# A change to a kernel

A Trainium2 kernel in raw Bass. Each change is traced through the code before it is run; then its result is given, and at the end why.

## The inputs

The reference program's inputs, by name, type and shape:

~~~text
x: float32 [64, 64, 128]
ctx_1024: float32 [64, 64, 128]
g_xattn: float32 [2]
g_ffn: float32 [2]
L0_xattn_Wq: float32 [128, 128]
L0_xattn_Wk: float32 [128, 128]
L0_xattn_Wv: float32 [128, 128]
L0_xattn_Wo: float32 [128, 128]
L0_ffn_ln1_w: float32 [2, 128]
L0_ffn_ln1_b: float32 [2, 128]
L0_ffn_ln2_w: float32 [2, 128]
L0_ffn_ln2_b: float32 [2, 128]
L0_ffn_wq: float32 [2, 128, 128]
L0_ffn_wk: float32 [2, 128, 128]
L0_ffn_wv: float32 [2, 128, 128]
L0_ffn_wo: float32 [2, 128, 128]
L0_ffn_bq: float32 [2, 128]
L0_ffn_bk: float32 [2, 128]
L0_ffn_bv: float32 [2, 128]
L0_ffn_bo: float32 [2, 128]
L0_ffn_gate_w: float32 [2, 128, 8]
L0_ffn_gate_b: float32 [2, 8]
L0_ffn_e_w1: float32 [2, 8, 128, 512]
L0_ffn_e_b1: float32 [2, 8, 512]
L0_ffn_e_w2: float32 [2, 8, 512, 128]
L0_ffn_e_b2: float32 [2, 8, 128]
L1_xattn_Wi_w: float32 [8, 384]
L1_xattn_Wi_b: float32 [8]
L1_xattn_Wf_w: float32 [8, 384]
L1_xattn_Wf_b: float32 [8]
L1_xattn_gn_w: float32 [128]
L1_xattn_gn_b: float32 [128]
L1_ffn_weight_int8: int8 [128, 128]
L1_ffn_weight_scale: float32 [128, 1]
L1_ffn_bias: float32 [128]
~~~

## The kernel

This version passes the check below. Parts that the changes do not touch are left out, as marked.

~~~python
from contextlib import ExitStack
import concourse.bass as bass
from concourse import mybir
P = 128
NSEQ, SEQ, D = 64, 64, 128
TOK = NSEQ * SEQ
NT = TOK // P
SPT = P // SEQ
HEADS, HD = 16, 8
MH, MHD = 8, 16
NE, DFF = 8, 512
CH = DFF // P
BLK = 512
NB = TOK // BLK
SUB = BLK // P
LAYERS = 2
EPS = 1e-5
NEG = -1e30
MAGIC = 12582912.0
ROW0_PAIRS = 3.0
F32 = mybir.dt.float32
BF16 = mybir.dt.bfloat16
# ... lines 23 to 25 left out
ALU = mybir.AluOpType
ACT = mybir.ActivationFunctionType
AXX = mybir.AxisListType.X
def seen(eng, sem, value):
    if isinstance(value, int) and value <= 0:
        return
    eng.wait_ge(sem, value)
def capped(value, most):
    return min(value, most) if isinstance(value, int) else value
def arrived(t, par, each):
    return (t - par) * (each // 2) + each
def pipeline(eng, steps, n=NT):
    last = max(lag for lag, _ in steps)
    head = (last + 2) // 2 * 2
    for i in range(head):
        for lag, fn in steps:
            if i - lag >= 0:
                fn(i - lag, (i - lag) % 2)
    with eng.Fori(head // 2, n // 2, 1) as pair:
        i0 = pair * 2
        for u in range(2):
            for lag, fn in steps:
                fn(i0 + (u - lag), (u - lag) % 2)
    for i in range(n, n + last):
        for lag, fn in steps:
            if i - lag < n:
                fn(i - lag, (i - lag) % 2)
def build(nc, A, out):
    with ExitStack() as ctx:
        def sb(name, shape, dt=F32):
            return ctx.enter_context(nc.sbuf_tensor(name, shape, dt))
        def psum(name, cols):
            return ctx.enter_context(nc.psum_tensor(name, [P, cols], F32))
        def sem(name):
            return ctx.enter_context(nc.semaphore(name))
        def tile(buf, t):
            return buf[:, bass.ds(t * P, P)]
# ... lines 63 to 118 left out
        vbd = sb("vbd", [P, 2, SPT, HEADS, HD + 1])
# ... lines 120 to 123 left out
        probs = work[:, 2048:4096].rearrange("p (b n) -> p b n", b=2)
# ... lines 125 to 178 left out
        ps_v = psum("ps_v", 512)
# ... lines 180 to 190 left out
        S = {n: sem(n) for n in names.split()}
# ... lines 192 to 194 left out
        CROSS, NORM0, SELF0, PRE0, SELF1, PRE1, MLSTM, NORM1 = (k * NT for k in range(8))
        ATT = {"x": 0, 0: NT, 1: 2 * NT, "m": 3 * NT}
        TB = {"x": 0, 0: NT, "p0": 2 * NT, 1: 3 * NT, "p1": 4 * NT, "m": 5 * NT}
        UPD = {"x": 0, 0: NT, 1: 2 * NT, "add": 3 * NT, "m": 3 * NT + 1}
# ... lines 199 to 202 left out
        CONSTS = []
        block = ctx.enter_context(nc.Block())
        ROUTE_EXP = 12
        ROUTE_LINKS = (ROUTE_EXP + 5, ROUTE_EXP + 6)
        B2_LINKS = 7 + SUB
        GN_LINKS = 11
        def ROUTE_AT(l, k):
            return sum(ROUTE_LINKS[:l]) + k
        q8ps = ps_x[:, :].bitcast(BF16)[:, 0:P]
        def vec(kind, l):
            c = 2 * kind + l
            return vec_t[:, c:c + 1]
        def b1col(l, e, c):
            k = 14 + (l * NE + e) * CH + c
            return vec_t[:, k:k + 1]
# ... lines 218 to 223 left out
        for name, at in row_loads:
            ap = A[name]
            n = 1
            for s_ in ap.shape:
                n *= s_
            flat = ap.rearrange("a b -> (b a)") if len(ap.shape) == 2 else ap
            small_loads.append((rows[0:1, at:at + n], flat.rearrange("(a n) -> a n", a=1)))
        small_loads.append((rows[0:1, R_GB1:R_GB1 + 8], A["L0_ffn_gate_b"][1:2, :]))
# ... lines 232 to 246 left out
        N_WLOADS = len(small_loads)
        @block.sync
        def _(sp):
            sp.dma_start(x_res[:, :].rearrange("p (t d) -> p t d", d=D), x_v).then_inc(S["x_loaded"], 16)
            for dst, src in small_loads[:N_WLOADS // 2]:
                sp.dma_start(dst, src).then_inc(S["weights_loaded"], 16)
            def ctx_load(base):
                def fn(t, par):
                    if base:
                        seen(sp, S["vb16_ready"], t - 1)
                    else:
                        seen(sp, S["ctx_used"], t - 1)
                    sp.dma_start(ctx_in[:, par, :], ctx_v[bass.ds(t, 1), :, :].rearrange("a p d -> p (a d)")
                                 ).then_inc(ctx_loaded[par], 16)
                    if base:
                        for g in range(2):
                            sp.dma_start(ctx_dup[g * SEQ:(g + 1) * SEQ, par, :, :],
                                         ctxd_v[bass.ds(t, 1), :, :, :].rearrange("a i s d -> i (a s) d")
                                         ).then_inc(dup_loaded[par], 16)
                return fn
            def expert_load(l):
                if l:
                    sp.wait_ge(S["yexp_ready"], NB * NE)
                sp.dma_start(w1[:, :, :], A["L0_ffn_e_w1"][l, :, :, :].rearrange("e d f -> d e f")
                             ).then_inc(S["ffn_w_loaded"], 16)
                sp.dma_start(w2[:, :, :, :], A["L0_ffn_e_w2"][l, :, :, :].rearrange("e (c p) d -> p e c d", p=P)
                             ).then_inc(S["ffn_w_loaded"], 16)
                for r in range(3):
                    sp.dma_start(b2src[r:r + 1, :, :], A["L0_ffn_e_b2"][l:l + 1, :, :]
                                 ).then_inc(S["ffn_w_loaded"], 16)
            pipeline(sp, [(0, ctx_load(0))])
            expert_load(0)
            expert_load(1)
            pipeline(sp, [(0, ctx_load(NT))])
            def store(t, par):
                sp.wait_ge(S["o3_ready"], t + 1)
                sp.dma_start(out_v[bass.ds(t, 1), :, :].rearrange("a p d -> p (a d)"), o3[:, par, :]
                             ).then_inc(out_stored[par], 16)
            pipeline(sp, [(0, store)])
            for par in range(2):
                sp.wait_ge(out_stored[par], 16 * (NT // 2))
        @block.gpsimd
        def _(pool):
            n = [0]
            def fresh(ins):
                n[0] += 1
                ins.then_inc(S["pool_const"], 1)
                pool.wait_ge(S["pool_const"], n[0])
            def select(ap, pattern, base, mult, cmp=ALU.is_ge, fill=0.0):
                fresh(pool.affine_select(out=ap, in_=ap, compare_op=cmp, fill=fill, base=base,
                                         pattern=pattern, channel_multiplier=mult))
# ... lines 298 to 303 left out
            fresh(pool.memset(mhalf[:, :], -0.5))
            for buf, hh, hd in ((kmask, 8, HD), (kmask4, 4, MHD)):
                for half in range(2):
                    part = buf[half * 64:(half + 1) * 64, :, :]
                    fresh(pool.memset(part, 1.0))
                    select(part, [[-hd, hh], [0, P]], 0, 1)
                    select(part, [[hd, hh], [0, P]], hd - 1, -1)
            for buf, hd in ((vmask, HD), (vmask16, MHD)):
                v = buf[:, :, :].rearrange("p (n g) d -> p n g d", g=2)
                fresh(pool.memset(buf[:, :, :], 0.0))
                for half in range(2):
                    fresh(pool.memset(v[half * 64:(half + 1) * 64, :, half, :], 1.0))
            fresh(pool.memset(vbd[:, :, :, :, :], 1.0))
            fresh(pool.memset(vbd16[:, :, :, :, :], 1.0))
            for buf, nh, hd in ((vbd, HEADS, HD), (vbd16, MH, MHD)):
                for half in range(2):
                    for par in range(2):
# ... lines 321 to 336 left out
            fresh(pool.memset(row3[:, :], 0.0))
            select(row3[:, :], [[-1, 3]], 0, 1, ALU.not_equal, 1.0)
            fresh(pool.iota(iota8[:, :, :], pattern=[[0, NT], [1, NE]], base=0, channel_multiplier=0,
                            allow_small_or_imprecise_dtypes=True))
            fresh(pool.iota(pair_int[:, :], pattern=[[1, SPT], [0, SEQ]], base=1, channel_multiplier=1))
            fresh(pool.memset(seq_tile[:, :, :], 1.0))
            select(seq_tile[:, :, :], [[-2, NT], [0, NE]], 0, 1)
            select(seq_tile[:, :, :], [[2, NT], [0, NE]], 1, -1)
            CONSTS.append(n[0])
            def rstd_step(base):
                def fn(t, par):
                    pool.wait_ge(S["vare_ready"], base + t + 1)
                    pool.tensor_tensor(rstd[:, par:par + 1], vare[:, par:par + 1], mhalf[:, 0:1], ALU.pow
                                       ).then_inc(S["rstd_ready"], 1)
                return fn
            def kbd_step(base):
                def fn(t, par):
                    pool.wait_ge(S["qk_ready"], base + t + 1)
                    seen(pool, S["scores_ready"], base + t - 1)
                    pool.tensor_tensor(kbd[:, par, :, :], kts[:, par:par + 1, :].to_broadcast([P, 8, P]),
                                       kmask[:, :, :], ALU.mult).then_inc(S["kbd_ready"], 1)
                return fn
            def ht_step(base):
                def fn(t, par):
                    pool.wait_ge(S["xts_ready"], TB[base] + t + 1)
                    pool.tensor_copy(tile(h_t, t), xts[:, par, :]).then_inc(S["ht_stored"], 1)
                return fn
            pipeline(pool, [(0, rstd_step(CROSS)), (1, kbd_step(ATT["x"]))])
            pipeline(pool, [(0, rstd_step(NORM0))])
            for l in range(LAYERS):
                pipeline(pool, [(0, rstd_step((SELF0, SELF1)[l])), (1, kbd_step(ATT[l]))])
                if l:
                    pool.wait_ge(S["yexp_ready"], NB * NE)
                pipeline(pool, [(0, rstd_step((PRE0, PRE1)[l])), (1, ht_step(f"p{l}"))])
            def kbd16_step(t, par):
                pool.wait_ge(S["xts_ready"], TB["m"] + t + 1)
                seen(pool, S["scores_ready"], ATT["m"] + t - 1)
                pool.tensor_tensor(kbd[:, par, 0:4, :], cts[:, par:par + 1, :].to_broadcast([P, 4, P]),
                                   kmask4[:, :, :], ALU.mult).then_inc(S["kbd_ready"], 1)
            def vbd16_step(t, par):
                pool.wait_ge(dup_loaded[par], arrived(t, par, 32))
                seen(pool, S["o_ready"], ATT["m"] + t - 1)
                pool.tensor_tensor(vbd16[:, par, :, :, 0:MHD].rearrange("p s h d -> p (s h) d"),
                                   ctx_dup[:, par, :, :].rearrange("p s (h d) -> p (s h) d", d=MHD),
                                   vmask16[:, :, :], ALU.mult).then_inc(S["vb16_ready"], 1)
            def adiag_step(t, par):
                pool.wait_ge(S["avec_ready"], t + 1)
                seen(pool, S["a_ready"], t - 1)
                pool.tensor_tensor(adiag[:, par, :, :], avec[:, par, :].unsqueeze(2).to_broadcast([P, MH, SEQ]),
                                   delta[:, :, :], ALU.mult).then_inc(S["adiag_ready"], 1)
            def grstd_step(t, par):
                pool.wait_ge(S["gve_ready"], t + 1)
                pool.tensor_tensor(grstd[:, par, :], gve[:, par, :], mhalf[:, 0:MH], ALU.pow
                                   ).then_inc(S["grstd_ready"], 1)
            def ybias_step(t, par):
                pool.wait_ge(S["yn_ready"], t + 1)
                seen(pool, S["x_updated"], UPD["m"] + t - 1)
                pool.tensor_tensor(ysq[:, par, :], yn[:, par, :], rowb[:, R_GNB:R_GNB + D], ALU.add
                                   ).then_inc(S["yb_ready"], 1)
            pipeline(pool, [(0, rstd_step(MLSTM)), (2, adiag_step), (1, kbd16_step), (2, vbd16_step),
                            (4, grstd_step), (4, ybias_step)])
            pipeline(pool, [(0, rstd_step(NORM1))])
            def o2_step(t, par):
                pool.wait_ge(S["o1_ready"], t + 1)
                seen(pool, S["o3_ready"], t - 1)
                pool.tensor_tensor(o2[:, par, :], o1[:, par, :], rowb[:, R_B1:R_B1 + D], ALU.add
                                   ).then_inc(S["o2_ready"], 1)
            pipeline(pool, [(0, o2_step)])
        @block.scalar
        def _(act):
            for dst, src in small_loads[N_WLOADS // 2:]:
                act.dma_start(dst, src).then_inc(S["weights_loaded"], 16)
            k = [0]
            def copied(dst, src):
                k[0] += 1
                act.wait_ge(S["setup_t"], k[0])
                nc.scalar.copy(dst, src).then_inc(S["setup_copied"], 1)
            copied(wx[:, :, :].rearrange("p a d -> p (a d)"), ps_s[:, 0:4 * D])
            copied(vec_t[:, :], ps_t[:, 0:78])
# ... lines 416 to 420 left out
            nc.scalar.activation(tg[:, :], rowb[:, R_G:R_G + 4], ACT.Tanh).then_inc(S["setup_copied"], 1)
            def evac_t(base, l, vk, both):
                def fn(t, par):
                    act.wait_ge(S["xt_ready"], TB[base] + t + 1)
                    if base in ("x", 0, 1):
                        seen(act, S["proj_ready"], ATT[base] + t - 1)
                    elif base == "m":
                        seen(act, S["scores_ready"], ATT["m"] + t - 1)
                        seen(act, S["gates_ps"], t - 1)
                        seen(act, S["kbd_ready"], ATT["m"] + t - 1)
                    else:
                        seen(act, S["ht_stored"], int(base[1]) * NT + t - 1)
                        if base == "p0":
                            seen(act, S["logits_ps"], t - 1)
                    if vk is None:
                        i = nc.scalar.copy(xts[:, par, :], ps_x[:, 0:P])
                    else:
                        i = nc.scalar.activation(xts[:, par, :], ps_x[:, 0:P], ACT.Identity,
                                                 bias=vec(vk + 1, l), scale=vec(vk, l))
                    if both:
                        i = nc.scalar.copy(cts[:, par, :], ps_x[:, P:2 * P])
                    i.then_inc(S["xts_ready"], 1)
                return fn
            def evac_qk(base, l):
                def fn(t, par):
                    act.wait_ge(S["proj_ready"], ATT[base] + t + 1)
                    seen(act, S["scores_ready"], ATT[base] + t - 1)
                    seen(act, S["kbd_ready"], ATT[base] + t - 1)
                    if l is None:
                        nc.scalar.copy(qts[:, par, :], ps_a[:, 0:P])
                        i = nc.scalar.copy(kts[:, par, :], ps_a[:, P:2 * P])
                    else:
                        nc.scalar.activation(qts[:, par, :], ps_a[:, 0:P], ACT.Identity, bias=vec(4, l))
                        i = nc.scalar.activation(kts[:, par, :], ps_a[:, P:2 * P], ACT.Identity, bias=vec(5, l))
                    i.then_inc(S["qk_ready"], 1)
                return fn
            def exp_step(base):
                def fn(t, par):
                    act.wait_ge(S["shifted_ready"], ATT[base] + t + 1)
                    seen(act, S["pt_ready"], ATT[base] + t - 1)
                    nc.scalar.activation(probs[:, par, :], shifted[:, par, :], ACT.Exp, scale=HD ** -0.5
                                         ).then_inc(S["probs_ready"], 1)
                return fn
            def evac_pt(base, width):
                def fn(t, par):
                    act.wait_ge(S["pt_ready"], ATT[base] + t + 1)
                    seen(act, S["o_ready"], ATT[base] + t - 1)
                    nc.scalar.copy(probs_t[:, par, 0:width], ps_t[:, 0:width]).then_inc(S["pts_ready"], 1)
                return fn
            def evac_yt(base, l):
                def fn(t, par):
                    act.wait_ge(S["yt_ready"], ATT[base] + t + 1)
                    seen(act, S["outp_ready"], ATT[base] + t - 1)
                    if l is None:
                        i = nc.scalar.copy(yts[:, par, :], ps_a[:, 0:P])
                    else:
                        i = nc.scalar.activation(yts[:, par, :], ps_a[:, 0:P], ACT.Identity, bias=vec(6, l))
                    i.then_inc(S["yts_ready"], 1)
                return fn
            def attention(base, l):
                pipeline(act, [(3, evac_pt(base, 1024)), (1, evac_t(base, l, None if l is None else 0, l is None)),
                               (1, evac_qk(base, l)), (2, exp_step(base)), (3, evac_yt(base, l))])
            def gelu_block(l):
                def fn(b, par):
                    for e in range(NE):
                        for c in range(CH):
                            k = c + 1 + e * CH
                            act.wait_ge(S["hid_ready"], l * NB * NE * CH + b * (NE * CH) + k)
                            if c == 0:
                                seen(act, S["yexp_ready"], l * NB * NE + b * NE + (e - 1))
                            nc.scalar.activation(gel[:, e % 2, c, :], (ps_s, ps_t)[c // 2][:, (c % 2) * BLK:(c % 2 + 1) * BLK],
                                                 ACT.Gelu, bias=b1col(l, e, c)).then_inc(S["gelu_ready"], 1)
                return fn
            attention("x", None)
            for l in range(LAYERS):
                attention(l, l)
                pipeline(act, [(1, evac_t(f"p{l}", l, 2, False))])
                act.wait_ge(S["route_link"], ROUTE_AT(l, ROUTE_EXP))
                nr = (P, NSEQ)[l]
                nt = (NT, 1)[l]
                nc.scalar.activation(e21[0:nr, 0:nt], e21[0:nr, 0:nt], ACT.Exp).then_inc(S["route_exp"], 1)
                fn = gelu_block(l)
                fn(0, 0)
                with act.Fori(1, NB, 1) as b:
                    fn(b, 0)
            def gate_exp(t, par):
                act.wait_ge(S["nabs_ready"], t + 1)
                nc.scalar.activation(gexp[:, par, :], gtmp[:, par, :], ACT.Exp).then_inc(S["gexp_ready"], 1)
                act.wait_ge(S["gexp_ready"], t + 1)
                nc.scalar.activation(gln[:, par, :], gexp[:, par, :], ACT.Ln, bias=1.0).then_inc(S["gln_ready"], 1)
            def decay_exp(t, par):
                act.wait_ge(S["shifted_ready"], ATT["m"] + t + 1)
                seen(act, S["ctil_ready"], t - 1)
                nc.scalar.activation(probs[:, par, 0:512], shifted[:, par, 0:512], ACT.Exp).then_inc(S["d_ready"], 1)
                act.wait_ge(S["negmd_ready"], t + 1)
                seen(act, S["yn_ready"], t - 1)
                nc.scalar.activation(emd[:, par, :], negmd[:, par, :], ACT.Exp).then_inc(S["emd_ready"], 1)
            pipeline(act, [(4, evac_pt("m", 512)), (1, evac_t("m", None, None, True)), (2, gate_exp), (3, decay_exp)])
            act.wait_ge(S["amrow_ps"], 1)
            nc.scalar.copy(amrow[:, :], ps_a[0:1, 0:P]).then_inc(S["amrow_done"], 1)
            def evac_q8(t, par):
                act.wait_ge(S["q8t_ps"], t + 1)
                seen(act, S["acc8_ready"], t - 1)
                nc.scalar.copy(q8t[:, par, :], q8ps[:, :]).then_inc(S["q8t_ready"], 1)
            pipeline(act, [(1, evac_q8)])
        @block.tensor
        def _(pe):
            pe.wait_ge(S["pool_const"], CONSTS[0])
            pe.wait_ge(S["weights_loaded"], 16 * N_WLOADS)
            def mm(o, a, b, start=True, stop=True):
                return nc.tensor.matmul(o, a, b, start=start, stop=stop, skip_group_check=True)
# ... lines 532 to 535 left out
            for k in range(3):
                i = nc.tensor.transpose(ps_o[:, k * 16:(k + 1) * 16], wg_raw[:, k, :], ident[0:16, 0:16])
            i.then_inc(S["setup_t"], 1)
            mm(ps_a[:, 0:512], ones_row[:, :], rows[:, 0:512]).then_inc(S["setup_t"], 1)
            mm(ps_v[:, 0:12], ones_row[:, :], rows[:, 512:524]).then_inc(S["setup_t"], 1)
            pe.wait_ge(S["dve_setup"], 1)
            nc.tensor.transpose(ps_x[:, 0:P], w8f[:, :], ident[:, :]).then_inc(S["setup_t"], 1)
            pe.wait_ge(S["setup_copied"], 7)
            def ctx_transpose(base, before):
                def fn(t, par):
                    seen(pe, S["xts_ready"], TB[base] + t)
                    pe.wait_ge(ctx_loaded[par], (8 * NT if base == "m" else 0) + arrived(t, par, 16))
                    if not isinstance(t, int):
                        before(t)
                    nc.tensor.transpose(ps_x[:, P:2 * P], ctx_in[:, par, :], ident[:, :]).then_inc(S["ctx_used"], 1)
                return fn
            def transposes(base, nbase):
                def fn(t, par):
                    pe.wait_ge(S["xn_ready"], nbase + t + 1)
                    seen(pe, S["xts_ready"], TB[base] + t)
                    nc.tensor.transpose(ps_x[:, 0:P], xn[:, par, :], ident[:, :]).then_inc(S["xt_ready"], 1)
                return fn
            def project(base, l):
                w = (lambda k: wx[:, k, :]) if l is None else (lambda k: wself[:, l, k, :])
                def fn(t, par):
                    kv = cts if l is None else xts
                    pe.wait_ge(S["xts_ready"], TB[base] + t + 1)
                    seen(pe, S["yts_ready"], ATT[base] + t - 2)
                    seen(pe, S["qk_ready"], ATT[base] + t)
                    mm(ps_a[:, 0:P], w(0), xts[:, par, :])
                    mm(ps_a[:, P:2 * P], w(1), kv[:, par, :])
                    seen(pe, S["x_updated"], UPD[base] + t - 2)
                    seen(pe, S["vbd_ready"], ATT[base] + t)
                    for s in range(SPT):
                        for g in range(2):
                            i = mm(ps_v[g * SEQ:(g + 1) * SEQ, s * D:(s + 1) * D],
                                   kv[:, par, s * SEQ:(s + 1) * SEQ], w(2))
                    i.then_inc(S["proj_ready"], 1)
                return fn
            def scores_need(base, t):
                pe.wait_ge(S["qk_ready"], ATT[base] + t + 1)
                pe.wait_ge(S["kbd_ready"], ATT[base] + t + 1)
                seen(pe, S["shifted_ready"], ATT[base] + t)
            def scores(base, masked):
                def fn(t, par):
                    if masked or isinstance(t, int):
                        scores_need(base, t)
                    if masked:
                        for r in range(2):
                            mm(ps_s3[:, r, :], identb[:, :], causal[:, :, :].rearrange("p a b -> p (a b)"),
                               True, False)
                    for s in range(SPT):
                        for r in range(2):
                            i = mm(ps_s3[s * 64:(s + 1) * 64, r, :],
                                   qts[r * 64:(r + 1) * 64, par, s * SEQ:(s + 1) * SEQ],
                                   kbd[r * 64:(r + 1) * 64, par, :, s * SEQ:(s + 1) * SEQ], not masked, True)
                    i.then_inc(S["scores_ready"], 1)
                return fn
            def transpose_probs(base, n, src):
                def fn(t, par):
                    if base == "m":
                        pe.wait_ge(S["ctil_ready"], t + 1)
                    else:
                        pe.wait_ge(S["probs_ready"], ATT[base] + t + 1)
                    seen(pe, S["pts_ready"], ATT[base] + t)
                    for j in range(n):
                        i = nc.tensor.transpose(ps_t[:, j * P:(j + 1) * P], src[:, par, j * P:(j + 1) * P], ident[:, :])
                    i.then_inc(S["pt_ready"], 1)
                return fn
            def weigh(base, buf, nh, hd):
                def fn(t, par):
                    pe.wait_ge(S["pts_ready"], ATT[base] + t + 1)
                    if base == "m":
                        pe.wait_ge(S["vb16_ready"], t + 1)
                        seen(pe, S["y_ready"], ATT[base] + t)
                    else:
                        pe.wait_ge(S["vbd_ready"], ATT[base] + t + 1)
                        seen(pe, S["y_ready"], ATT[base] + t)
                    o = ps_o[:, 0:SPT * nh * (hd + 1)].rearrange("p (s n) -> p s n", s=SPT)
                    for j in range(nh // 2):
                        a = 2 * j * (hd + 1)
                        i = mm(o[:, :, a:a + 2 * (hd + 1)], probs_t[:, par, j * P:(j + 1) * P],
                               buf[:, par, :, 2 * j:2 * j + 2, :].rearrange("p s h d -> p s (h d)"))
                    i.then_inc(S["o_ready"], 1)
                return fn
            def transpose_y(base):
                def fn(t, par):
                    pe.wait_ge(S["y_ready"], ATT[base] + t + 1)
                    pe.wait_ge(S["qk_ready"], ATT[base] + capped(t + 3, NT))
                    nc.tensor.transpose(ps_a[:, 0:P], y[:, par, :], ident[:, :]).then_inc(S["yt_ready"], 1)
                return fn
            def out_project(base, l):
                def fn(t, par):
                    pe.wait_ge(S["yts_ready"], ATT[base] + t + 1)
                    pe.wait_ge(S["vbd_ready"], ATT[base] + capped(t + 3, NT))
                    if l is None:
                        i = mm(ps_v[:, 0:D], yts[:, par, :], wx[:, 3, :])
                    else:
                        mm(ps_v[:, 0:D], yts[:, par, :], wself[:, l, 3, :], True, False)
                        i = mm(ps_v[:, 0:D], ones_row[:, :], rows[:, R_BO + l * D:R_BO + (l + 1) * D], False, True)
                    i.then_inc(S["outp_ready"], 1)
                return fn
            def attention(base, l, nbase):
                early = [] if l is not None else [(1, ctx_transpose(base, lambda t: scores_need(base, t - 1)))]
                pipeline(pe, early + [(2, scores(base, l is not None)), (1, transposes(base, nbase)),
                              (3, weigh(base, vbd, HEADS, HD)), (1, project(base, l)),
                              (2, transpose_probs(base, HEADS // 2, probs)), (3, transpose_y(base)),
                              (3, out_project(base, l))])
            def logits_step(t, par):
                pe.wait_ge(S["xts_ready"], TB["p0"] + t + 1)
                seen(pe, S["logits_sb"], t)
                mm(ps_a[:, 0:NE], xts[:, par, :], gatew[:, 0, :], True, False)
                mm(ps_a[:, 0:NE], ones_row[:, :], rows[:, R_GB0:R_GB0 + NE], False, True
                   ).then_inc(S["logits_ps"], 1)
            def expert_block(l):
                def hidden(b, e):
                    for c in range(CH):
                        seen(pe, S["gelu_ready"], l * NB * NE * CH + b * (NE * CH) + (e - 1) * CH + c + 1)
                        mm((ps_s, ps_t)[c // 2][:, (c % 2) * BLK:(c % 2 + 1) * BLK], w1[:, e, c * P:(c + 1) * P],
                           h_t[:, bass.ds(b * BLK, BLK)]).then_inc(S["hid_ready"], 1)
                def second(b, e):
                    bank = (ps_o, ps_v)[e % 2]
                    seen(pe, S["acc_ready"], l * NB * NE + b * NE + (e - 1))
                    mm(bank[:, :], ones3[:, :], b2rows[:, e, :, :].rearrange("p s d -> p (s d)"), True, False)
                    for c in range(CH):
                        pe.wait_ge(S["gelu_ready"], l * NB * NE * CH + b * (NE * CH) + e * CH + c + 1)
                        for s in range(SUB):
                            i = mm(bank[:, s * D:(s + 1) * D], gel[:, e % 2, c, s * P:(s + 1) * P],
                                   w2[:, e, c, :], False, c == CH - 1)
                    i.then_inc(S["yexp_ready"], 1)
                def fn(b, par):
                    hidden(b, 0)
                    for e in range(NE):
                        if e + 1 < NE:
                            hidden(b, e + 1)
                        second(b, e)
                return fn
            attention("x", None, CROSS)
            for l in range(LAYERS):
                attention(l, l, (SELF0, SELF1)[l])
                steps = [(1, transposes(f"p{l}", (PRE0, PRE1)[l]))]
                if l == 0:
                    steps.append((1, logits_step))
                pipeline(pe, steps)
                if l == 1:
                    pe.wait_ge(S["hmean_ready"], 1)
# ... lines 682 to 693 left out
            def gates_step(t, par):
                pe.wait_ge(S["xts_ready"], TB["m"] + t + 1)
                seen(pe, S["csum_sb"], t)
                for k, a in enumerate((xts, cts, cts)):
                    mm(ps_a[:, 0:16], a[:, par, :], wg_t[:, k, :], k == 0, False)
                mm(ps_a[:, 0:16], ones_row[:, :], rows[:, R_GI:R_GI + 16], False, True).then_inc(S["gates_ps"], 1)
            def csum_step(t, par):
                pe.wait_ge(S["lsig_ready"], t + 1)
                mm(ps_a[:, 16:24], block_tri[:, :], lsig[:, par, :]).then_inc(S["csum_ps"], 1)
            def decay_step(t, par):
                pe.wait_ge(S["adiag_ready"], t + 1)
                seen(pe, S["shifted_ready"], ATT["m"] + t)
                mm(ps_t[:, 512:1024], identb[:, :], causal[:, :, :].rearrange("p a b -> p (a b)"), True, False)
                mm(ps_t[:, 512:1024], block_ones[:, :], adiag[:, par, :, :].rearrange("p a b -> p (a b)"),
                   False, True).then_inc(S["a_ready"], 1)
            def scores16_need(t):
                pe.wait_ge(S["kbd_ready"], ATT["m"] + t + 1)
                seen(pe, S["ctil_ready"], t)
            def scores16(t, par):
                if isinstance(t, int):
                    scores16_need(t)
                for s in range(SPT):
                    for r in range(2):
                        i = mm(ps_s3[s * 64:(s + 1) * 64, r, 0:4 * SEQ],
                               xts[r * 64:(r + 1) * 64, par, s * SEQ:(s + 1) * SEQ],
                               kbd[r * 64:(r + 1) * 64, par, 0:4, s * SEQ:(s + 1) * SEQ])
                i.then_inc(S["scores_ready"], 1)
            pipeline(pe, [(3, decay_step), (1, ctx_transpose("m", lambda t: scores16_need(t - 2))), (3, scores16),
                          (1, transposes("m", MLSTM)),
                          (4, weigh("m", vbd16, MH, MHD)), (2, csum_step), (1, gates_step),
                          (3, transpose_probs("m", MH // 2, ctil))])
            pe.wait_ge(S["amax_ready"], 1)
# ... lines 726 to 728 left out
            def q8_transpose(t, par):
                pe.wait_ge(S["q8_ready"], t + 1)
                seen(pe, S["q8t_ready"], t)
                nc.tensor.transpose(q8ps[:, :], q8[:, par, :], identb[:, :]).then_inc(S["q8t_ps"], 1)
            def q8_product(t, par):
                pe.wait_ge(S["q8t_ready"], t + 1)
                seen(pe, S["o1_ready"], t)
                mm(ps_o[:, 0:D], q8t[:, par, :], w8t[:, :]).then_inc(S["acc8_ready"], 1)
            pipeline(pe, [(1, q8_transpose), (2, q8_product)])
        @block.vector
        def _(dve):
            V = nc.vector
            dve.wait_ge(S["weights_loaded"], 16 * N_WLOADS)
            V.tensor_copy(w8f[:, :], w8[:, :].bitcast(I8)).then_inc(S["dve_setup"], 1)
            dve.wait_ge(S["setup_copied"], 7)
            V.tensor_scalar(coef[:, 0:1], tg[:, 0:1], ROW0_PAIRS, None, ALU.mult).then_inc(S["dve_setup"], 1)
            V.tensor_scalar(rowb[:, 0:2 * D], rowb[:, 0:2 * D], tg[:, 1:2], None, ALU.mult).then_inc(S["dve_setup"], 1)
            dve.wait_ge(S["dve_setup"], 3)
            dve.wait_ge(S["x_loaded"], 16)
            dve.wait_ge(S["pool_const"], CONSTS[0])
            V.tensor_scalar(pair_int[:, :], pair_int[:, :], 1, None, ALU.bitwise_and).then_inc(S["dve_setup"], 1)
            dve.wait_ge(S["dve_setup"], 4)
            V.tensor_copy(pair_sel[:, :], pair_int[:, :]).then_inc(S["dve_setup"], 1)
            def sums_step(src):
                def fn(t, par):
                    V.bn_stats(stats[:, par, :], tile(src, t)).then_inc(S["bn_done"], 1)
                return fn
            def stats_step(base):
                def fn(t, par):
                    if isinstance(t, int):
                        dve.wait_ge(S["bn_done"], base + t + 1)
                    V.bn_aggr(mv[:, par, :], stats[:, par, :]).then_inc(S["stats_ready"], 1)
                    dve.wait_ge(S["stats_ready"], base + t + 1)
                    V.tensor_scalar(vare[:, par:par + 1], mv[:, par, 1:2], EPS, None, ALU.add
                                    ).then_inc(S["vare_ready"], 1)
                return fn
            def norm_step(src, base, tb):
                def fn(t, par):
                    dve.wait_ge(S["bn_done"], base + capped(t + 2, NT))
                    dve.wait_ge(S["rstd_ready"], base + t + 1)
                    seen(dve, S["xt_ready"], TB[tb] + t - 1)
                    V.tensor_scalar(xn[:, par, :], tile(src, t), mv[:, par, 0:1], rstd[:, par:par + 1],
                                    ALU.subtract, ALU.mult).then_inc(S["xn_ready"], 1)
                return fn
            def vbd_step(base):
                def fn(t, par):
                    dve.wait_ge(S["proj_ready"], ATT[base] + t + 1)
                    seen(dve, S["o_ready"], ATT[base] + t - 1)
                    V.tensor_tensor(vbd[:, par, :, :, 0:HD].rearrange("p s h d -> p (s h) d"),
                                    ps_v[:, 0:2 * D].rearrange("p (n d) -> p n d", d=HD), vmask[:, :, :],
                                    ALU.mult).then_inc(S["vbd_ready"], 1)
                return fn
            def shift_step(base):
                def fn(t, par):
                    dve.wait_ge(S["scores_ready"], ATT[base] + t + 1)
                    s3 = ps_s[:, :].rearrange("p (h k) -> p h k", k=SEQ)
                    V.tensor_reduce(rowmax[:, par, :], s3, AXX, ALU.max).then_inc(S["max_ready"], 1)
                    dve.wait_ge(S["max_ready"], ATT[base] + t + 1)
                    seen(dve, S["probs_ready"], ATT[base] + t - 1)
                    V.tensor_tensor(shifted[:, par, :].rearrange("p (h k) -> p h k", k=SEQ), s3,
                                    rowmax[:, par, :].unsqueeze(2).to_broadcast([P, HEADS, SEQ]), ALU.subtract
                                    ).then_inc(S["shifted_ready"], 1)
                return fn
            def y_step(base):
                def fn(t, par):
                    dve.wait_ge(S["o_ready"], ATT[base] + t + 1)
                    seen(dve, S["yt_ready"], ATT[base] + t - 1)
                    o = ps_o[:, 0:SPT * HEADS * (HD + 1)].rearrange("p (s h d) -> p s h d", s=SPT, h=HEADS)
                    for s in range(SPT):
                        r = slice(64 * s, 64 * s + 64)
                        i = V.reciprocal(recip[r, par, :].unsqueeze(2), o[r, s, :, HD:HD + 1])
                    i.then_inc(S["recip_ready"], 1)
                    dve.wait_ge(S["recip_ready"], ATT[base] + t + 1)
                    for s in range(SPT):
                        r = slice(64 * s, 64 * s + 64)
                        i = V.tensor_tensor(y[r, par, :].rearrange("p (h d) -> p h d", d=HD), o[r, s, :, 0:HD],
                                            recip[r, par, :].unsqueeze(2).to_broadcast([64, HEADS, HD]), ALU.mult)
                    i.then_inc(S["y_ready"], 1)
                return fn
            def add_step(base, dst, scale):
                def fn(t, par):
                    dve.wait_ge(S["outp_ready"], ATT[base] + t + 1)
                    V.scalar_tensor_tensor(tile(dst, t), ps_v[:, 0:D], scale, tile(dst, t), ALU.mult, ALU.add
                                           ).then_inc(S["x_updated"], 1)
                return fn
            def attention(base, src, nbase, scale):
                pipeline(dve, [(0, sums_step(src)), (1, norm_step(src, nbase, base)), (0, stats_step(nbase)), (2, shift_step(base)),
                               (3, y_step(base)), (1, vbd_step(base)), (3, add_step(base, src, scale))])
            def plain_norm(src, dst, base, upd):
                def fn(t, par):
                    dve.wait_ge(S["bn_done"], base + capped(t + 2, NT))
                    dve.wait_ge(S["rstd_ready"], base + t + 1)
                    V.tensor_scalar(tile(dst, t), tile(src, t), mv[:, par, 0:1], rstd[:, par:par + 1],
                                    ALU.subtract, ALU.mult).then_inc(S["xn_ready"], 1)
                dve.wait_ge(S["x_updated"], upd)
                pipeline(dve, [(0, sums_step(src)), (1, fn), (0, stats_step(base))])
                dve.wait_ge(S["xn_ready"], base + NT)
            def best_two(rows_, n, l):
                k = [ROUTE_AT(l, 0)]
                def link(i):
                    k[0] += 1
                    i.then_inc(S["route_link"], 1)
                    dve.wait_ge(S["route_link"], k[0])
                r = slice(0, rows_)
                lg, c1, c2 = logits[r, 0:n, :], cw[r, 0:n, :], oneh[r, 0:n, :]
                def wide(v):
                    return v[r, 0:n].unsqueeze(2).to_broadcast([rows_, n, NE])
                def first_best(best, hot):
                    link(V.tensor_reduce(best[r, 0:n], lg, AXX, ALU.max))
                    link(V.tensor_tensor(hot, lg, wide(best), ALU.is_equal))
                    link(V.scalar_tensor_tensor(cand[r, 0:n, :], hot, -float(NE), iota8[r, 0:n, :], ALU.mult, ALU.add))
                    link(V.tensor_reduce(first[r, 0:n], cand[r, 0:n, :], AXX, ALU.min))
                    link(V.tensor_tensor(hot, cand[r, 0:n, :], wide(first), ALU.is_equal))
                first_best(best1, c1)
                link(V.scalar_tensor_tensor(lg, c1, NEG, lg, ALU.mult, ALU.add))
                first_best(best2, c2)
                link(V.tensor_tensor(e21[r, 0:n], best2[r, 0:n], best1[r, 0:n], ALU.subtract))
                dve.wait_ge(S["route_exp"], l + 1)
                link(V.tensor_scalar(tw2[r, 0:n], e21[r, 0:n], 1.0, None, ALU.add))
                link(V.reciprocal(tw1[r, 0:n], tw2[r, 0:n]))
                link(V.tensor_tensor(tw2[r, 0:n], e21[r, 0:n], tw1[r, 0:n], ALU.mult))
# ... lines 850 to 852 left out
                if l == 0:
                    i.then_inc(S["route_done"], 1)
                else:
                    link(i)
                assert k[0] == ROUTE_AT(l, ROUTE_LINKS[l])
            def top_step(t, par):
                dve.wait_ge(S["logits_ps"], t + 1)
                V.tensor_copy(logits[:, bass.ds(t, 1), :], ps_a[:, 0:NE].unsqueeze(1)).then_inc(S["logits_sb"], 1)
            def split_b2(l):
                k = [B2_LINKS * l]
                def link(i):
                    k[0] += 1
                    i.then_inc(S["rs_link"], 1)
                    dve.wait_ge(S["rs_link"], k[0])
# ... lines 867 to 870 left out
                link(V.tensor_tensor(b2lo[:, :, :], b2a[:, :, :], b2mid[:, :, :], ALU.subtract))
                link(V.tensor_scalar(b2a[:, :, :], b2hi[:, :, :], row3[:, 0:1], None, ALU.mult))
                link(V.scalar_tensor_tensor(b2a[:, :, :], b2mid[:, :, :], row3[:, 1:2], b2a[:, :, :], ALU.mult, ALU.add))
                link(V.scalar_tensor_tensor(b2a[:, :, :], b2lo[:, :, :], row3[:, 2:3], b2a[:, :, :], ALU.mult, ALU.add))
# ... lines 875 to 877 left out
            def weigh_experts(l):
                def fn(b, par):
                    for e in range(NE):
                        bank = (ps_o, ps_v)[e % 2]
                        dve.wait_ge(S["yexp_ready"], l * NB * NE + b * NE + (e + 1))
                        seen(dve, S["acc_ready"], l * NB * NE + b * NE + e)
                        for s in range(SUB):
                            t = b * SUB + s
                            i = V.scalar_tensor_tensor(tile(inner, t), bank[:, s * D:(s + 1) * D],
                                                       cw[:, bass.ds(t, 1), e], tile(inner, t), ALU.mult, ALU.add)
                        i.then_inc(S["acc_ready"], 1)
                return fn
            attention("x", x_res, CROSS, coef[:, 0:1])
            plain_norm(x_res, inner, NORM0, UPD["x"] + NT)
            for l in range(LAYERS):
                attention(l, inner, (SELF0, SELF1)[l], 1.0)
                dve.wait_ge(S["x_updated"], UPD[l] + NT)
                nb_ = (PRE0, PRE1)[l]
                steps = [(0, sums_step(inner)), (1, norm_step(inner, nb_, f"p{l}")), (0, stats_step(nb_))]
                if l == 0:
                    steps.append((1, top_step))
                pipeline(dve, steps)
                if l == 0:
                    dve.wait_ge(S["logits_sb"], NT)
                    split_b2(0)
                    best_two(P, NT, 0)
                    dve.wait_ge(S["route_done"], 1)
                else:
                    dve.wait_ge(S["ht_stored"], 2 * NT)
                    V.tensor_reduce(hmean[:, :], h_t[:, :].rearrange("p (q i) -> p q i", i=SEQ), AXX, ALU.add
# ... lines 908 to 925 left out
            V.scalar_tensor_tensor(x_res[:, :], inner[:, :], tg[:, 2:3], x_res[:, :], ALU.mult, ALU.add
                                   ).then_inc(S["x_updated"], 1)
            dve.wait_ge(S["x_updated"], UPD["m"])
            def gates_copy(t, par):
                dve.wait_ge(S["gates_ps"], t + 1)
                V.tensor_copy(gates[:, par, :], ps_a[:, 0:16]).then_inc(S["gates_sb"], 1)
                dve.wait_ge(S["gates_sb"], t + 1)
                seen(dve, S["gexp_ready"], t - 1)
                V.scalar_tensor_tensor(gtmp[:, par, :], gates[:, par, 8:16], -1.0, gates[:, par, 8:16], ALU.mult,
                                       ALU.min).then_inc(S["nabs_ready"], 1)
            def lsig_step(t, par):
                dve.wait_ge(S["gln_ready"], t + 1)
                seen(dve, S["csum_ps"], t - 1)
                V.scalar_tensor_tensor(lsig[:, par, :], gates[:, par, 8:16], 0.0, gln[:, par, :], ALU.min, ALU.subtract
                                       ).then_inc(S["lsig_ready"], 1)
            def avec_step(t, par):
                dve.wait_ge(S["csum_ps"], t + 1)
                V.tensor_copy(csum[:, par, :], ps_a[:, 16:24]).then_inc(S["csum_sb"], 1)
                dve.wait_ge(S["csum_sb"], t + 1)
                seen(dve, S["adiag_ready"], t - 1)
                V.tensor_tensor(avec[:, par, :], gates[:, par, 0:8], csum[:, par, :], ALU.subtract
                                ).then_inc(S["avec_ready"], 1)
            def decay_shift(t, par):
                dve.wait_ge(S["a_ready"], t + 1)
                a3 = ps_t[:, 512:1024].rearrange("p (h k) -> p h k", k=SEQ)
                V.tensor_reduce(rowmax[:, par, 0:MH], a3, AXX, ALU.max).then_inc(S["max_ready"], 1)
                dve.wait_ge(S["max_ready"], ATT["m"] + t + 1)
                seen(dve, S["d_ready"], t - 1)
                V.tensor_tensor(shifted[:, par, 0:512].rearrange("p (h k) -> p h k", k=SEQ), a3,
                                rowmax[:, par, 0:MH].unsqueeze(2).to_broadcast([P, MH, SEQ]), ALU.subtract
                                ).then_inc(S["shifted_ready"], 1)
                seen(dve, S["emd_ready"], t - 1)
                V.scalar_tensor_tensor(negmd[:, par, :], csum[:, par, :], -1.0, rowmax[:, par, 0:MH], ALU.mult,
                                       ALU.subtract).then_inc(S["negmd_ready"], 1)
            def ctil_step(t, par):
                dve.wait_ge(S["d_ready"], t + 1)
                dve.wait_ge(S["scores_ready"], ATT["m"] + t + 1)
                seen(dve, S["pt_ready"], ATT["m"] + t - 1)
                V.tensor_tensor(ctil[:, par, :].rearrange("p (r n) -> p r n", r=2), ps_s3[:, :, 0:4 * SEQ],
                                probs[:, par, 0:512].rearrange("p (r n) -> p r n", r=2), ALU.mult
                                ).then_inc(S["ctil_ready"], 1)
            def h_step(t, par):
                k = [0]
                def link(i):
                    k[0] += 1
                    i.then_inc(S["gn_link"], 1)
                    dve.wait_ge(S["gn_link"], GN_LINKS * t + k[0])
# ... lines 973 to 975 left out
                for s, r in enumerate(halves):
                    i = V.tensor_scalar(rs[r, par, :].unsqueeze(2), o[r, s, :, MHD:MHD + 1], 0.25, None, ALU.mult)
                link(i)
                link(V.scalar_tensor_tensor(rs[:, par, :], rs[:, par, :], -1.0, rs[:, par, :], ALU.mult, ALU.max))
# ... lines 980 to 1003 left out
                dve.wait_ge(S["yb_ready"], t + 1)
                V.tensor_tensor(tile(x_res, t), tile(x_res, t), ysq[:, par, :], ALU.add).then_inc(S["x_updated"], 1)
            pipeline(dve, [(0, sums_step(x_res)), (1, norm_step(x_res, MLSTM, "m")), (0, stats_step(MLSTM)), (3, decay_shift),
                           (2, lsig_step), (3, ctil_step), (2, avec_step), (1, gates_copy), (4, h_step)])
# ... lines 1008 to 1022 left out
            def quantise(t, par):
                V.tensor_scalar(qa[:, par, :], tile(inner, t), xscale[:, 1:2], -128.0, ALU.mult, ALU.max
                                ).then_inc(S["fin_link"], 1)
                dve.wait_ge(S["fin_link"], 5 + 2 * t + 1)
                V.tensor_scalar(qb[:, par, :], qa[:, par, :], 127.0, MAGIC, ALU.min, ALU.add).then_inc(S["fin_link"], 1)
                dve.wait_ge(S["fin_link"], 5 + 2 * t + 2)
                seen(dve, S["q8t_ps"], t - 1)
                V.tensor_scalar(q8[:, par, :], qb[:, par, :], MAGIC, None, ALU.subtract).then_inc(S["q8_ready"], 1)
            def dequantise(t, par):
                dve.wait_ge(S["acc8_ready"], t + 1)
                seen(dve, S["o2_ready"], t - 1)
                V.scalar_tensor_tensor(o1[:, par, :], ps_o[:, 0:D], xscale[:, 0:1], rowb[:, R_WS:R_WS + D], ALU.mult,
                                       ALU.mult).then_inc(S["o1_ready"], 1)
            def finish(t, par):
                dve.wait_ge(S["o2_ready"], t + 1)
                seen(dve, out_stored[par], arrived(t, par, 16) - 16)
                V.scalar_tensor_tensor(o3[:, par, :], o2[:, par, :], tg[:, 3:4], tile(x_res, t), ALU.mult, ALU.add
                                       ).then_inc(S["o3_ready"], 1)
            pipeline(dve, [(0, quantise), (2, dequantise), (3, finish)])
_INS = ['x', 'ctx_1024', 'g_xattn', 'g_ffn', 'L0_xattn_Wq', 'L0_xattn_Wk', 'L0_xattn_Wv', 'L0_xattn_Wo',
# ... lines 1043 to 1047 left out
def kernel(**inputs):
# ... lines 1049 to 1054 left out
    for name in _INS:
# ... lines 1056 to 1059 left out
        args[name] = nc.dram_tensor(f"in_{name}_dram", a.shape, _mybir.dt.from_np(a.dtype), kind="ExternalInput").ap()
    out = nc.dram_tensor("out_0_dram", (NSEQ, SEQ, D), _mybir.dt.float32, kind="ExternalOutput").ap()
# ... lines 1062 to 1065 left out
~~~

## The check

Each version is built for the chip and then run in the instruction-level simulator with its race detector on. The run must end, and the outputs must be finite and agree with the reference within bounds. A version can fail by a data race, a semaphore race, a deadlock, NaN or inf, wrong values, a read of memory that it has not written, or a refusal by the build. The simulator fills memory that was never written with NaN and refuses most reads of bytes that still belong to an earlier tile. The race detector takes semaphore waits and drains, with what follows from them, as order. Queue order serves between TensorE's matmuls and transposes, except in the row-tile case below; on another engine it does not order a compute instruction's write after an earlier compute instruction's read, whatever the distance. It also counts as data races, when nothing orders them, two engines on one PSUM bank and 32-partition quadrant, reads included; two matmuls from different row tiles of one tiling mode into one bank and quadrant; and two Pool instructions in which different Q7 cores both read or both write the same 16 partitions, the cores being counted from each operand's start partition. A wait on an engine's compute instruction covers its earlier compute instructions. Most reads of SBUF or PSUM bytes last written under another tensor's name are refused, padding included.

## Change 1, to the kernel above

~~~diff
--- before.py
+++ after.py
@@ -361,10 +361,10 @@
                     pool.wait_ge(S["xts_ready"], TB[base] + t + 1)
                     pool.tensor_copy(tile(h_t, t), xts[:, par, :]).then_inc(S["ht_stored"], 1)
                 return fn
-            pipeline(pool, [(0, rstd_step(CROSS)), (1, kbd_step(ATT["x"]))])
+            pipeline(pool, [(0, rstd_step(CROSS)), (2, kbd_step(ATT["x"]))])
             pipeline(pool, [(0, rstd_step(NORM0))])
             for l in range(LAYERS):
-                pipeline(pool, [(0, rstd_step((SELF0, SELF1)[l])), (1, kbd_step(ATT[l]))])
+                pipeline(pool, [(0, rstd_step((SELF0, SELF1)[l])), (2, kbd_step(ATT[l]))])
                 if l:
                     pool.wait_ge(S["yexp_ready"], NB * NE)
                 pipeline(pool, [(0, rstd_step((PRE0, PRE1)[l])), (1, ht_step(f"p{l}"))])
@@ -478,8 +478,8 @@
                     i.then_inc(S["yts_ready"], 1)
                 return fn
             def attention(base, l):
-                pipeline(act, [(3, evac_pt(base, 1024)), (1, evac_t(base, l, None if l is None else 0, l is None)),
-                               (1, evac_qk(base, l)), (2, exp_step(base)), (3, evac_yt(base, l))])
+                pipeline(act, [(4, evac_pt(base, 1024)), (2, evac_qk(base, l)), (3, exp_step(base)),
+                               (1, evac_t(base, l, None if l is None else 0, l is None)), (5, evac_yt(base, l))])
             def gelu_block(l):
                 def fn(b, par):
                     for e in range(NE):
@@ -560,11 +560,11 @@
                 def fn(t, par):
                     kv = cts if l is None else xts
                     pe.wait_ge(S["xts_ready"], TB[base] + t + 1)
-                    seen(pe, S["yts_ready"], ATT[base] + t - 2)
+                    seen(pe, S["yts_ready"], ATT[base] + t - 3)
                     seen(pe, S["qk_ready"], ATT[base] + t)
                     mm(ps_a[:, 0:P], w(0), xts[:, par, :])
                     mm(ps_a[:, P:2 * P], w(1), kv[:, par, :])
-                    seen(pe, S["x_updated"], UPD[base] + t - 2)
+                    seen(pe, S["x_updated"], UPD[base] + t - 3)
                     seen(pe, S["vbd_ready"], ATT[base] + t)
                     for s in range(SPT):
                         for g in range(2):
@@ -621,13 +621,13 @@
             def transpose_y(base):
                 def fn(t, par):
                     pe.wait_ge(S["y_ready"], ATT[base] + t + 1)
-                    pe.wait_ge(S["qk_ready"], ATT[base] + capped(t + 3, NT))
+                    pe.wait_ge(S["qk_ready"], ATT[base] + capped(t + 4, NT))
                     nc.tensor.transpose(ps_a[:, 0:P], y[:, par, :], ident[:, :]).then_inc(S["yt_ready"], 1)
                 return fn
             def out_project(base, l):
                 def fn(t, par):
                     pe.wait_ge(S["yts_ready"], ATT[base] + t + 1)
-                    pe.wait_ge(S["vbd_ready"], ATT[base] + capped(t + 3, NT))
+                    pe.wait_ge(S["vbd_ready"], ATT[base] + capped(t + 4, NT))
                     if l is None:
                         i = mm(ps_v[:, 0:D], yts[:, par, :], wx[:, 3, :])
                     else:
@@ -636,11 +636,11 @@
                     i.then_inc(S["outp_ready"], 1)
                 return fn
             def attention(base, l, nbase):
-                early = [] if l is not None else [(1, ctx_transpose(base, lambda t: scores_need(base, t - 1)))]
-                pipeline(pe, early + [(2, scores(base, l is not None)), (1, transposes(base, nbase)),
-                              (3, weigh(base, vbd, HEADS, HD)), (1, project(base, l)),
-                              (2, transpose_probs(base, HEADS // 2, probs)), (3, transpose_y(base)),
-                              (3, out_project(base, l))])
+                early = [] if l is not None else [(1, ctx_transpose(base, lambda t: scores_need(base, t - 2)))]
+                pipeline(pe, early + [(3, scores(base, l is not None)), (4, transpose_probs(base, HEADS // 2, probs)),
+                                      (2, project(base, l)), (1, transposes(base, nbase)),
+                                      (4, weigh(base, vbd, HEADS, HD)), (5, transpose_y(base)),
+                                      (5, out_project(base, l))])
             def logits_step(t, par):
                 pe.wait_ge(S["xts_ready"], TB["p0"] + t + 1)
                 seen(pe, S["logits_sb"], t)
@@ -812,8 +812,8 @@
                                            ).then_inc(S["x_updated"], 1)
                 return fn
             def attention(base, src, nbase, scale):
-                pipeline(dve, [(0, sums_step(src)), (1, norm_step(src, nbase, base)), (0, stats_step(nbase)), (2, shift_step(base)),
-                               (3, y_step(base)), (1, vbd_step(base)), (3, add_step(base, src, scale))])
+                pipeline(dve, [(0, sums_step(src)), (1, norm_step(src, nbase, base)), (0, stats_step(nbase)), (3, shift_step(base)),
+                               (4, y_step(base)), (2, vbd_step(base)), (5, add_step(base, src, scale))])
             def plain_norm(src, dst, base, upd):
                 def fn(t, par):
                     dve.wait_ge(S["bn_done"], base + capped(t + 2, NT))
~~~

### Trace

**Step 1. The hunks, in order.** NT = 4096/128 = 32.
- Pool: `kbd_step` goes from lag 1 to 2 for "x", 0 and 1 (kts, kbd; qk_ready, scores_ready, kbd_ready).
- ACT `attention`: evac_pt 3→4, evac_qk 1→2, exp 2→3, evac_t stays 1 but moves after exp, evac_yt 3→5 (ps_t, ps_a, ps_x, shifted, probs).
- `project`: yts_ready and x_updated thresholds go from t-2 to t-3 (ps_a, ps_v).
- `transpose_y`, `out_project`: qk_ready and vbd_ready thresholds go from t+3 to t+4, capped at NT.
- PE `attention`: ctx_transpose 1 with need for t-2, scores 3, transpose_probs 4, project 2, transposes 1, weigh 4, transpose_y 5, out_project 5.
- DVE `attention`: shift 3, y 4, vbd 2, add 5; sums, norm and stats are unchanged.

**Step 2. Loop bounds.** PE, ACT and DVE have last = 5, so head = 7//2*2 = 6 and `Fori(3, 16)`; the tail is i = 32..36. Pool has last = 2, head = 4, tail 32..33. The smallest looped t is 6-5 = 1, and all parities follow (u-lag)%2, which matches an even i0. Every t from 0 to 31 runs once.

**Step 3. Hoisted need.** For "x" with a looped t, scores does not call `scores_need`. Does the hoisted one name the right tile? ctx_transpose has t = i-1, so need(t-2) = need(i-3), and scores runs i-3 just after it. In the head and tail t is int, and `if masked or isinstance(t, int)` calls it directly. At i = 6 the wait is for qk_ready 4, kbd_ready 4, shifted_ready 3, all for scores(3). Correct.

**Step 4. ps_x.** ctx_transpose(i-1) and transposes(i-1) both wait for xts_ready ≥ i-1, which is evac_t(i-2), the last reader. evac_t(i-1) waits for xt_ready i. It overwrites xts/cts slot i-3 after `seen(act, S["proj_ready"], ATT[base] + t - 1)`, which is i-2, so project(i-3) has finished. That closes both the bank and the slots.

**Step 5. ps_a.** Project(i-2) follows transpose_y(i-6). Its yts threshold t-3 = i-5 counts evac_yt(i-6); qk_ready i-2 counts evac_qk(i-3). Transpose_y(i-5) then waits for qk_ready t+4 = i-1, evac_qk(i-2). In the tail, where project is gone, transpose_y(30) follows out_project(29), which waited for yts_ready 30. The bank stays ordered by that wait.

**Step 6. ps_s, ps_t, ps_o and the double buffers.**
- Scores(t) waits for shifted_ready t, transpose_probs(t) for pts_ready t, weigh(t) for y_ready t: each is the previous reader of its bank.
- evac_qk(t) waits for scores_ready t-1 and kbd_ready t-1; kbd(t) waits for scores_ready t-1; vbd(t) waits for o_ready t-1. Each releases slot t-2.
- exp(t) waits for pt_ready t-1, shift(t) for probs_ready t-1, evac_pt(t) for o_ready t-1, y(t) for yt_ready t-1, evac_yt(t) for outp_ready t-1. These depend on tile number rather than lag, and remain sufficient.

**Step 7. Could the new order hang?** Middle trip i = 10:
- PE: ctx_transpose(9), scores(7), transpose_probs(6), project(8), transposes(9), weigh(6), transpose_y(5), out_project(5).
- The first four need only work of trip 9 (SP's ctx_load(9), evac_t(8), kbd(7), shift(6), exp(6), evac_pt(5), evac_qk(7), evac_yt(4), add(4), vbd(7)).
- Transposes(9) needs norm(9), early in DVE trip 10. Weigh(6) needs evac_pt(6), first on ACT, fed by transpose_probs(6).
- Transpose_y(5) needs evac_qk(8), fed by project(8). Out_project(5) needs evac_yt(5), behind exp(7) and evac_t(9), and vbd(8).
- DVE: shift(7), y(6), vbd(8), add(5). vbd(8) needs o_ready 7, weigh(6), which lies ahead of out_project(5).
- Pool: rstd(10) needs stats(10), ahead of shift; kbd(8) follows evac_qk(8).

No cycle appears, so this is live.

**Step 8. ps_v in steady state.** `seen(pe, S["x_updated"], UPD[base] + t - 3)` with t = i-2 gives i-5, which is add(i-6), the reader of out_project(i-6). vbd_ready i-2 covers vbd(i-3). Out_project(i-5) waits for vbd_ready i-1, which is vbd(i-2). So add(t-1) before out_project(t) is protected indirectly, through the project between them.

**Step 9. ps_v in the tail.** The last project is project(31) at i = 33, waiting for 28 updates (base 0). From i = 34 on, `out_project` writes ps_v with no x_updated wait. What orders add(t-1) before out_project(t) then?
- Previously y and add both had lag 3, so add(t-1) was issued a trip before y(t), and y_ready t+1 covered it.
- Now DVE runs y(t) in trip t+4 and add(t-1) in that same trip, after y(t). A wait on y(t) no longer covers it.

i = 34, out_project(29): y_ready 30 is y(29), in DVE trip 33, ahead of add(28). However, yts_ready 30 comes from evac_yt(29), which sits behind exp(31) on ACT. exp(31) waits for shifted_ready 32, shift(31) in DVE trip 34, issued after add(28). That closes tile 29.

i = 35, out_project(30), against add(29) in DVE trip 34:
- DVE trip 34 is shift(31), y(30), add(29).
- PE trip 35: transpose_probs(31) waits for probs_ready 32, resting on shift(31), ahead of add(29). Weigh(31) waits for pts_ready 32, vbd_ready 32, y_ready 31; y(30) is ahead of add(29). Transpose_y(30) waits for y_ready 31 and qk_ready 32.
- Out_project(30) waits for yts_ready 31 and `capped(t + 4, NT)` = 32 on vbd_ready; vbd(31) ran in DVE trip 33.
- ACT trip 35: evac_pt(31) waits for pt_ready 32 and o_ready 30. exp has no tile. evac_yt(30) waits for yt_ready 31 and outp_ready 29.

No wait reaches add(29) or anything after it on DVE. add(29) starts after outp_ready 30 and reads `ps_v[:, 0:D]`; out_project(30) writes `ps_v[:, 0:D]` after the same point. This is an unordered write against a read of the same bytes, and an unordered PE and DVE access to one bank and all quadrants. The Trainium skill's PSUM page says such an overlap is a collision that the chip does not arbitrate.

**Step 10. Other places.** At i = 36, out_project(31) needs add(30), in DVE trip 35 after y(31); y_ready 32 does not cover it: the same fault. Self-attention 0 and 1 share these step lists, so the gap repeats there. The phase changes themselves are ordered on the tensors that move: plain_norm waits for x_updated, and the p-norm for UPD[l] + NT.

**Step 11. Weighing.** The lags are consistent in head and steady state, and no hang, shape or placement fault shows. The tail of the first cross-attention leaves out_project(30) unordered with add(29) on ps_v. The missing order exists on every schedule, so a detector that counts only waits should meet it there, even if timing would keep the values right. The forecast is a data race, first in the "x" phase.

Verdict before the run: it fails with a data race (chance of passing: 4 in 100).

### Result

The version failed with a data race.

~~~text
PsumBankConflict: PSUM bank conflict (core 0): PE WRITE(ps_v) and the earlier DVE READ(ps_v) both use PSUM bank 7, partitions 0-31, and nothing orders them: the earlier instruction is DVE instruction #383 and engine PE is only synchronized with DVE instructions through #382.
Prior Instruction I-5223 : DVE TensorScalarPtr wait:S[outp_ready]>=30 out=[dt.float32@x_res_set+3712:[[4096, 128], [1, 128]]] in=[dt.float32@ps_v_set:[[512, 128], [1, 128]], dt.float32@coef_set:[[4, 128], [1, 1]], dt.float32@x_res_set+3712:[[4096, 128], [1, 128]]] op0=AluOpType.mult reverse0=False op1=AluOpType.add reverse1=False apply_transpose=False is_tensor_scalar_addr=False is_scalar_tensor_tensor=True is_tensor_tensor_scan=False negate_second_output=False  update:S[x_updated]++1
Current Instruction I-2457 :  PE Matmult wait:S[vbd_ready]>=32 out=[dt.float32@ps_v_set:[[512, 128], [1, 128]]] in=[dt.float32@wx_set+384:[[512, 128], [1, 128]], dt.float32@yts_set:[[256, 128], [1, 128]]] start_tensor_calc=True stop_tensor_calc=True tile_size=(128, 128) tile_position=(0, 0)  update:S[outp_ready]++1
~~~

## Trying a fix

Step 9 found this. The DVE read of ps_v waiting for outp_ready>=30 is add(29), instruction #383; the PE write after vbd_ready>=32 is out_project(30). PE knows DVE only through #382. `out_project` needs its own x_updated wait, which also covers step 10's places.

~~~diff
--- before.py
+++ after.py
@@ -629,4 +629,5 @@
                     pe.wait_ge(S["yts_ready"], ATT[base] + t + 1)
                     pe.wait_ge(S["vbd_ready"], ATT[base] + capped(t + 4, NT))
+                    seen(pe, S["x_updated"], UPD[base] + t)
                     if l is None:
                         i = mm(ps_v[:, 0:D], yts[:, par, :], wx[:, 3, :])
~~~

The count UPD[base] + t is reached by add(t-1), the last reader of ps_v before out_project(t) from tail trip 34 on. In the loop, vbd(t+3) already lies behind that add, so the wait adds no cycle; in the tail add(t-1) needs only out_project(t-1) and earlier work. The bases match 32 updates per attention phase. The remaining risk is a second fault in a self-attention phase, which the first run never reached. Chance of passing: 90 in 100.

The patched version passed the check.

The pass confirms that `out_project` lacked only the order after the previous add. The patch cures the fault (the patched version was not run on a chip) and keeps every new lag. In the loop and in tail trips 32 and 33, where vbd(t+3) and not add(t-1) is the last reader of ps_v before `out_project`, the `vbd_ready` wait already implied this order, so no overlap there is given up. The add is the last reader from trip 34 on. The same line serves tile 31 and both self-attention phases; no run tested those places alone.

## Why change 1 failed

The rule that decides this is that PE and DVE on one PSUM bank and quadrant need an order made by waits; the check and the Trainium skill's PSUM page both give it. Before the change y and add shared lag 3, so `add_step` for t-1 came a trip ahead of y(t), whose `y_ready` count covered it.

A chip does not arbitrate such an overlap, so harm is possible. The work between out_project(29) and out_project(30), such as transpose_y(30) and evac_yt(30), leaves add(29) time to finish, but no wait makes sure that it has (not run).

The trace in hindsight. Step 9 decided it, and its contrast with tile 29 holds: evac_yt(29) sits behind exp(31), which rests on shift(31), issued after add(28). Step 8's recount holds as well: threshold i-5 means add(i-6).

Step 10's second fault, at tile 31, is real by the code, but the failing run stopped before it. The patched version closes it, since `x_updated` must there reach 31, and `UPD[base]` carries the same order into the self-attention phases. The pass supports step 7's finding that the new order does not hang. It also agrees with step 5, which closes ps_a without an extra wait.

To carry over. When pipeline lags on one engine are split so that a read or a write moves behind the instruction whose semaphore used to cover it, recheck each later access that relied on that count, in the head and the loop and also in the drain trips, where the waits of earlier-finishing steps are gone.
